# A change to a kernel

A Trainium2 kernel in Tile for eight cores. Each change is traced through the code before it is run; then its result is given, and at the end why.

## The inputs

From the reference program:

~~~python
kernel_name = 'mk_prb_d1_jaxref_r8_80b134'
~~~

The reference program's inputs, by name, type and shape, before any split over the cores:

~~~text
L0_attn_x: bfloat16 [4, 1024, 128]
L0_attn_wq: bfloat16 [128, 128]
L0_attn_bq: bfloat16 [128]
L0_attn_wk: bfloat16 [128, 128]
L0_attn_bk: bfloat16 [128]
L0_attn_wv: bfloat16 [128, 128]
L0_attn_bv: bfloat16 [128]
L0_attn_wo: bfloat16 [128, 128]
L0_attn_bo: bfloat16 [128]
L0_ffn_norm_scale: bfloat16 [128]
L0_ffn_gate_w: bfloat16 [32, 128]
L0_ffn_gate_b: bfloat16 [32]
L0_ffn_w1: bfloat16 [32, 256, 128]
L0_ffn_b1: bfloat16 [32, 256]
L0_ffn_w2: bfloat16 [32, 128, 128]
L0_ffn_b2: bfloat16 [32, 128]
~~~

## The kernel

This version passes the check below.

~~~python
import ml_dtypes
import numpy as np
from concourse import bass, mybir
F32 = mybir.dt.float32
BF = mybir.dt.bfloat16
FH = mybir.dt.float16
ALU = mybir.AluOpType
ACT = mybir.ActivationFunctionType
AXX = mybir.AxisListType.X
NEG = -1e30
ALPHA = 1.702
SCMAX = float(7 * ALPHA / (1 + np.exp(-7 * ALPHA)))
EPS = 1e-5
R8 = ("core_a", "core_b", "hbm")
LAG = 2
LWV = (1, 4, 7, 11, 15)
LNV = (6, 7, 8)
def input_shard_spec():
    return {
        "L0_attn_x": (("core_a", "core_b"), None, None),
        "L0_ffn_w1": (R8, None, None),
        "L0_ffn_w2": (R8, None, None),
        "L0_ffn_b1": (R8, None),
    }
def kernel(tc, ins, outs):
    nc = tc.nc
    V, S, G, T = nc.vector, nc.scalar, nc.gpsimd, nc.tensor
    g = lambda n: ins["L0_" + n]
    bf = ml_dtypes.bfloat16
    cst = np.zeros((128, 516), np.float32)
    cst[:, :128] = np.eye(128)
    jj, pp = np.arange(130)[None, :], np.arange(128)[:, None]
    cst[:, 128:258] = np.where(jj >= pp + 2, 0, NEG)
    cst[:, 258:388] = np.where(jj <= pp, 0, NEG)
    cst[0, 388:] = -1 / 128
    c_id = nc.inline_tensor(cst.astype(bf), "c_id")
    rk = np.zeros((2, 3, 1024), np.float32)
    for h in range(2):
        rk[h, 0, :512] = 1
        rk[h, 1, 511] = 1
        rk[h, 0, 512:] = NEG * h
        rk[h, 1, 512] = NEG * (1 - h)
        rk[h, 2, 512:] = 1
    rk = rk[:, [2, 0, 1]]
    c_rk = nc.inline_tensor(rk.reshape(6, 1024).astype(bf), "c_rk")
    c_hf = nc.inline_tensor(np.repeat(np.array([1, 0], np.float32), 128)[:, None], "c_hf")
    E = mybir.EngineType
    with tc.sbuf_pool(name="sb", bufs=1) as sb, tc.psum_pool(name="pw", bufs=3) as pw, tc.psum_pool(name="pm", bufs=1) as pm, tc.psum_pool(name="pa", bufs=1) as pa, tc.sbuf_pool(name="wk", bufs=4) as wk, tc.tile_pool(name="dr", bufs=1, space=bass.MemoryType.DRAM) as dr:
        with tc.manual_schedule(engines={E.PE, E.Activation, E.DVE}):
            t_ = lambda shape, dt, name: sb.tile(shape, dt, name=name)
            wup = t_([128, 512], BF, "wup")
            V.memset(wup[:], 0.0)
            warm = t_([128, 8], BF, "warm")
            wps = pw.tile([128, 512], F32, name="wps", tag="w")
            for i in range(9):
                T.matmul(wps[:], lhsT=wup[:, 0:128], rhs=wup[:], start=True, stop=True)
            ones1 = t_([1, 128], BF, "ones1")
            V.memset(ones1[:], 1.0)
            bcc = t_([1, 1024], BF, "bcc")
            vt = t_([128, 8, 129], BF, "vt")
            V.memset(vt[:, :, 128:129], 1.0)
            rkt = t_([128, 1024], BF, "rkt")
            onr = t_([128, 128], BF, "onr")
            V.memset(rkt[:], 0.0)
            V.memset(onr[:], 0.0)
            V.memset(onr[0:1, :], 1.0)
            hh = nc.sync.partition_id() & 1
            x = g("attn_x")[0]
            xk = t_([128, 8, 128], BF, "xk")
            cid = t_([128, 516], BF, "cid")
            wat = t_([128, 4, 128], BF, "wat")
            hf = t_([128, 1], F32, "hf")
            w1n = t_([128, 4, 2, 128], BF, "w1n")
            w2n = t_([128, 4, 128], BF, "w2n")
            ncol = t_([128, 1], BF, "ncol")
            gwn = t_([32, 128], BF, "gwn")
            nsb = t_([32, 128], BF, "nsb")
            bcol = t_([128, 2], BF, "bcol")
            gbb = t_([128, 32], BF, "gbb")
            bor = t_([1, 128], BF, "bor")
            b2n = t_([32, 128], BF, "b2n")
            wa = lambda i, n: (wat[:, i], g("attn_" + n)[:, :])
            nc.scalar.dma_start(out=cid[:], in_=c_id[:, :])
            nc.scalar.dma_start(out=w1n[:], in_=g("ffn_w1").rearrange("e (p t) h -> p e t h", t=2))
            S.copy(out=warm[:], in_=wup[:, 0:8])
            nc.scalar.dma_start(out=bcc[:], in_=g("ffn_b1").rearrange("e f -> (e f)").unsqueeze(0))
            for o, i in [(ncol[:], g("ffn_norm_scale")[:].unsqueeze(1)),
                         (gwn[:], g("ffn_gate_w")[:, :]),
                         (nsb[:], g("ffn_norm_scale")[:].partition_broadcast(32)),
                         (bcol[:, 0:1], g("attn_bq")[:].unsqueeze(1)),
                         (gbb[:], g("ffn_gate_b")[:].partition_broadcast(128)),
                         (bcol[:, 1:2], g("attn_bv")[:].unsqueeze(1))]:
                G.dma_start(out=o, in_=i)
            for o, i in [(xk[:, 0:4], x[bass.ds(hh * 512, 512), :].rearrange("(p n) d -> p n d", n=4)),
                         (w2n[:], g("ffn_w2").rearrange("e h f -> h e f")),
                         (xk[:, 4:8], x[bass.ds(512 - hh * 512, 512), :].rearrange("(p n) d -> p n d", n=4)),
                         wa(0, "wq"), wa(1, "wk"), wa(2, "wv"), wa(3, "wo"),
                         (rkt[0:3], c_rk[bass.ds(hh * 3, 3), :]),
                         (hf[:], c_hf[bass.ds(hh * 128, 128), :]),
                         (bor[:], g("attn_bo")[:].unsqueeze(0)),
                         (b2n[:], g("ffn_b2")[:, :])]:
                nc.sync.dma_start(out=o, in_=i)
            idb = cid[:, 0:128]
            cfs = cid[0:1, 388:516]
            mhalf = t_([128, 4], F32, "mhalf")
            G.memset(mhalf[:], -0.5)
            onesc = t_([128, 128], BF, "onesc")
            G.memset(onesc[:], 1.0 / 128)
            ti = t_([128, 32], F32, "ti")
            G.iota(ti[:], pattern=[[1, 32]], base=0, channel_multiplier=0, allow_small_or_imprecise_dtypes=True)
            acc = pa.tile([128, 4, 128], F32, name="acc")
            wt = pw.tile([128, 8, 128], BF, name="wt", tag="w")
            for e in range(4):
                for k in range(2):
                    T.transpose(wt[:, e * 2 + k], w1n[:, e, k], idb)
            nidb = t_([128, 128], BF, "nidb")
            V.tensor_scalar(out=nidb[:], in0=idb, scalar1=-1.0, scalar2=None, op0=ALU.mult)
            st = t_([128, 8, 6], F32, "st")
            mv = t_([128, 8, 2], F32, "mv")
            ve = t_([128, 12], F32, "ve")
            rr = t_([128, 12], F32, "rr")
            nsc = t_([128, 1], F32, "nsc")
            r12 = rr[:, 4:8]
            for a in (0, 4):
                for i in range(a, a + 4):
                    V.bn_stats(out=st[:, i], in_=xk[:, i])
                    if i > a:
                        V.bn_aggr(out=mv[:, i - 1], in_=st[:, i - 1])
                V.bn_aggr(out=mv[:, a + 3], in_=st[:, a + 3])
                if a == 0:
                    V.tensor_copy(out=nsc[:], in_=ncol[:, 0:1])
                V.tensor_scalar(out=ve[:, a * 2:a * 2 + 4], in0=mv[:, a:a + 4, 1], scalar1=EPS, scalar2=None, op0=ALU.add)
                G.tensor_tensor(out=rr[:, a * 2:a * 2 + 4], in0=ve[:, a * 2:a * 2 + 4], in1=mhalf[:], op=ALU.pow)
                if a == 0:
                    V.tensor_scalar(out=ve[:, 4:8], in0=mv[:, 0:4, 1], scalar1=1.0 + EPS, scalar2=EPS * EPS, op0=ALU.mult, op1=ALU.add)
                    G.tensor_tensor(out=r12, in0=ve[:, 4:8], in1=mhalf[:], op=ALU.pow)
            gw32 = t_([32, 128], F32, "gw32")
            gsum = t_([32, 2], F32, "gsum")
            ghl = t_([32, 2, 128], BF, "ghl")
            nb1 = t_([128, 8], F32, "nb1")
            xn = t_([128, 8, 128], BF, "xn")
            tb = t_([128, 4, 128], BF, "tb")
            o12 = t_([128, 4], F32, "o12")
            xT = t_([128, 512], BF, "xT")
            xnT = t_([128, 1024], BF, "xnT")
            tT = t_([128, 512], BF, "tT")
            waT = t_([128, 3, 128], BF, "waT")
            AW = t_([128, 2, 128], BF, "AW")
            bqk = t_([128, 1], F32, "bqk")
            mine = t_([128, 4, 3, 128], BF, "mine")
            ws = t_([128, 4, 2, 128], BF, "ws")
            W = t_([128, 4, 8, 384], BF, "W")
            def spin(tile, n):
                for _ in range(n):
                    T.matmul(tile, lhsT=wup[:, 0:128], rhs=wup[:], start=True, stop=True)
            def xn_a(i):
                S.activation(out=xn[:, i], in_=xk[:, i], func=ACT.Identity, scale=rr[:, i + i // 4 * 4:i + i // 4 * 4 + 1], bias=nb1[:, i:i + 1])
            def xn_v(i):
                V.tensor_scalar(out=xn[:, i], in0=xk[:, i], scalar1=mv[:, i, 0:1], scalar2=rr[:, i + 4:i + 5], op0=ALU.subtract, op1=ALU.mult)
            for i in range(4):
                T.matmul(acc[:, i], lhsT=xk[:, i], rhs=idb, start=True, stop=True)
            bsv = bcc[:].rearrange("p (e f t) -> p e t f", e=4, t=2)
            cp = pw.tile([128, 4, 2, 128], F32, name="cp", tag="w")
            for e in range(4):
                T.matmul(cp[:, e], lhsT=cfs, rhs=bsv[:, e], start=(e % 2 == 0), stop=False)
            wt2 = pm.tile([128, 4, 128], BF, name="wt2", tag="m")
            for e in range(4):
                T.transpose(wt2[:, e], w2n[:, e], idb)
            for u in range(2):
                S.activation(out=ws[:, u * 2:u * 2 + 2].rearrange("p e k f -> p (e k) f"), in_=wt[:, u * 4:u * 4 + 4], func=ACT.Copy, scale=nsc[:, 0:1])
            S.copy(out=mine[:, :, 2], in_=wt2[:])
            V.scalar_tensor_tensor(out=nb1[:, 0:4], in0=mv[:, 0:4, 0], scalar=-1.0, in1=rr[:, 0:4], op0=ALU.mult, op1=ALU.mult)
            for u in range(2):
                T.matmul(cp[:, u * 2:u * 2 + 2], lhsT=onesc[:], rhs=ws[:, u * 2:u * 2 + 2], start=False, stop=True)
                V.tensor_tensor(out=mine[:, u * 2:u * 2 + 2, 0], in0=ws[:, u * 2:u * 2 + 2, 0], in1=cp[:, u * 2:u * 2 + 2, 0], op=ALU.subtract)
                V.scalar_tensor_tensor(out=mine[:, u * 2:u * 2 + 2, 1], in0=ws[:, u * 2:u * 2 + 2, 1], scalar=7.0 / 128, in1=cp[:, u * 2:u * 2 + 2, 1], op0=ALU.add, op1=ALU.subtract)
            with tc.collective(replica_groups=[list(range(8))], shared_outs=[W[:]], sems=4) as cc:
                for e in range(4):
                    cc.remote_dma_broadcast_einops(W[:, e], mine[:, e].rearrange("p k f -> p (k f)"), remote_sem=cc.sems[e], repeat="R p f -> S p R f")
                for e in range(4):
                    cc.wait_inc(cc.sems[e], 16, acquire=[W[:, e]])
            for i in range(4):
                xn_a(i)
            V.tensor_tensor(out=o12[:], in0=mv[:, 0:4, 0], in1=r12, op=ALU.mult)
            V.tensor_tensor(out=gw32[:], in0=gwn[:], in1=nsb[:], op=ALU.mult)
            V.tensor_scalar(out=o12[:], in0=o12[:], scalar1=-1.0, scalar2=1.0, op0=ALU.mult, op1=ALU.add)
            V.reduce_sum(out=gsum[:, 0:1], in_=gw32[:], axis=AXX)
            for i in range(4):
                V.tensor_scalar(out=tb[:, i], in0=xk[:, i], scalar1=r12[:, i:i + 1], scalar2=o12[:, i:i + 1], op0=ALU.mult, op1=ALU.add)
                if i == 0:
                    V.scalar_tensor_tensor(out=nb1[:, 4:8], in0=mv[:, 4:8, 0], scalar=-1.0, in1=rr[:, 8:12], op0=ALU.mult, op1=ALU.mult)
                    V.tensor_scalar(out=gsum[:, 1:2], in0=gsum[:, 0:1], scalar1=1.0 / 128, scalar2=None, op0=ALU.mult)
                if i == 2:
                    V.tensor_scalar(out=gw32[:], in0=gw32[:], scalar1=gsum[:, 1:2], scalar2=None, op0=ALU.subtract)
            xn_v(4)
            V.tensor_copy(out=ghl[:, 0], in_=gw32[:])
            xn_v(5)
            V.tensor_tensor(out=ghl[:, 1], in0=gw32[:], in1=ghl[:, 0], op=ALU.subtract)
            wap = pw.tile([128, 3, 128], BF, name="wap", tag="w")
            for i in range(3):
                T.transpose(wap[:, i], wat[:, i], idb)
            aps = pw.tile([128, 512], F32, name="aps", tag="w")
            spin(aps[:], 3)
            S.copy(out=waT[:], in_=wap[:])
            xn_a(6)
            T.matmul(aps[:, 256:257], lhsT=waT[:, 1], rhs=bcol[:, 0:1], start=True, stop=True)
            T.matmul(aps[:, 0:128], lhsT=waT[:, 0], rhs=waT[:, 1], start=True, stop=True)
            T.matmul(aps[:, 128:256], lhsT=waT[:, 2], rhs=wat[:, 3], start=True, stop=True)
            S.copy(out=AW[:].rearrange("p k f -> p (k f)"), in_=aps[:, 0:256])
            xnp = pw.tile([128, 8, 128], BF, name="xnp", tag="w")
            for i in range(4):
                T.transpose(xnp[:, i], xn[:, i], idb)
            S.copy(out=xnT[:, 0:512], in_=xnp[:, 0:4].rearrange("p n f -> p (n f)"))
            xn_a(7)
            ttp = pm.tile([128, 4, 128], BF, name="ttp", tag="m")
            for i in range(4):
                T.transpose(ttp[:, i], tb[:, i], idb)
            V.tensor_copy(out=tT[:], in_=ttp[:].rearrange("p n f -> p (n f)"))
            V.tensor_copy(out=bqk[:], in_=aps[:, 256:257])
            gbf = t_([128, 32], F32, "gbf")
            V.scalar_tensor_tensor(out=gbf[:], in0=ti[:], scalar=-(2.0 ** -20), in1=gbb[:], op0=ALU.mult, op1=ALU.add)
            qp = pw.tile([128, 512], F32, name="qp", tag="w")
            spin(qp[:], 2)
            T.matmul(qp[:], lhsT=AW[:, 0], rhs=xnT[:, 0:512], start=True, stop=True)
            qT = t_([128, 512], BF, "qT")
            S.activation(out=qT[:], in_=qp[:], func=ACT.Identity, bias=bqk[:, 0:1])
            gtp = pm.tile([128, 2, 32], BF, name="gtp", tag="m")
            for k in range(2):
                T.transpose(gtp[:, k], ghl[:, k], idb[0:32, 0:32])
            gwT = t_([128, 2, 32], BF, "gwT")
            V.tensor_copy(out=gwT[:], in_=gtp[:])
            for i in range(4, 8):
                T.transpose(xnp[:, i], xn[:, i], idb)
            S.copy(out=xnT[:, 512:1024], in_=xnp[:, 4:8].rearrange("p n f -> p (n f)"))
            S.copy(out=xT[:], in_=acc[:].rearrange("p n f -> p (n f)"))
            qTo = t_([128, 512], BF, "qTo")
            V.tensor_scalar(out=qTo[:], in0=qT[:], scalar1=hf[:, 0:1], scalar2=None, op0=ALU.mult)
            cb = t_([128, 4, 8, 512], BF, "cb")
            held = {}
            rnd = lambda p: ((p % 8) // 2, p % 2 * 4, p // 8)
            lane = lambda p: V if p in LWV else G
            def lin(p):
                e, r, h = rnd(p)
                lp = pw.tile([128, 4, 256], F32, name="lp", tag="w")
                for i in range(4):
                    T.matmul(lp[:, i], lhsT=W[:, e, r + i, 128:256], rhs=tT[:, h * 256:h * 256 + 256], start=True, stop=True)
                rl = wk.tile([128, 4, 256], FH, name="rl", bufs=8)
                if p in LNV:
                    V.tensor_scalar(out=rl[:], in0=lp[:], scalar1=0.0, scalar2=14.0, op0=ALU.max, op1=ALU.min)
                else:
                    S.activation(out=rl[:], in_=lp[:], func=ACT.Relu)
                held[p] = rl
            def lcl(p):
                lc = wk.tile([128, 4, 256], BF, name="lc", bufs=13)
                V.tensor_scalar(out=lc[:], in0=held[p][:], scalar1=14.0, scalar2=-6.0, op0=ALU.min, op1=ALU.add)
                held[p] = lc
            def lwt(p):
                e, r, h = rnd(p)
                lw = wk.tile([128, 4, 256], BF, name="lw", bufs=12)
                lane(p).tensor_tensor(out=lw[:], in0=held[p][:], in1=cb[:, e, r:r + 4, h * 256:h * 256 + 256], op=ALU.mult)
                held[p] = lw
            def glu(p):
                e, r, h = rnd(p)
                gp = pw.tile([128, 4, 256], F32, name="gp", tag="w")
                for i in range(4):
                    with tc.issue_after(last_s.ins):
                        T.matmul(gp[:, i], lhsT=W[:, e, r + i, 0:128], rhs=tT[:, h * 256:h * 256 + 256], start=True, stop=True)
                sg = wk.tile([128, 4, 256], BF, name="sg")
                with tc.issue_after(last_e.ins):
                    S.activation(out=sg[:], in_=gp[:], func=ACT.Silu, scale=ALPHA)
                sc = wk.tile([128, 4, 256], BF, name="sc")
                V.tensor_scalar(out=sc[:], in0=sg[:], scalar1=SCMAX, scalar2=1.0 / ALPHA, op0=ALU.min, op1=ALU.mult)
                held[p] = held[p], sc
            def mix(p):
                lw, sc = held[p]
                u = wk.tile([128, 4, 256], BF, name="u")
                V.tensor_tensor(out=u[:], in0=sc[:], in1=lw[:], op=ALU.mult)
                held[p] = u
            def back(p):
                e, r, h = rnd(p)
                u = held.pop(p)
                for i in range(4):
                    for n in range(2):
                        T.matmul(accs[h][:, n], lhsT=u[:, i, n * 128:(n + 1) * 128], rhs=W[:, e, r + i, 256:384], start=False, stop=(p % 8 == 7 and i == 3 and n == 1))
            off = lambda m, n: 0 if m - n >= 2 else (2 if m - n == -3 else 1)
            bq = lambda s: cid[:, 128 + 2 - s:128 + 2 - s + 128]
            bk = lambda s: cid[:, 258 + s:258 + s + 128]
            mxb = t_([128, 4], BF, "mxb")
            s0s = {}
            def score(n):
                s0 = pw.tile([128, 1024], F32, name="s0", tag="w")
                ql = qT[:, n * 128:(n + 1) * 128]
                T.matmul(s0[:, 0:512], lhsT=ql, rhs=xnT[:, 0:512], start=True, stop=False)
                for m in range(4):
                    T.matmul(s0[:, m * 128:(m + 1) * 128], lhsT=idb, rhs=bq(off(m, n)), start=False, stop=(m == 3))
                T.matmul(s0[:, 512:1024], lhsT=qTo[:, n * 128:(n + 1) * 128], rhs=xnT[:, 512:1024], start=True, stop=False)
                T.matmul(s0[:, 512:1024], lhsT=rkt[:, n * 128:(n + 1) * 128], rhs=rkt[:, 512:1024], start=False, stop=True)
                s0s[n] = s0
            def rowmax(n):
                V.reduce_max(out=mxb[:, n:n + 1], in_=s0s[n][:], axis=AXX)
            lin(0)
            score(0)
            gps = pm.tile([128, 4, 32], F32, name="gps", tag="m")
            for i in range(4):
                for k in range(2):
                    T.matmul(gps[:, i], lhsT=xT[:, i * 128:(i + 1) * 128], rhs=gwT[:, k], start=(k == 0), stop=(k == 1))
            lin(1)
            score(1)
            lin(2)
            score(2)
            lin(3)
            rowmax(0)
            lg = t_([128, 4, 32], F32, "lg")
            V.tensor_tensor(out=lg[:], in0=gps[:], in1=r12.unsqueeze(2).to_broadcast([128, 4, 32]), op=ALU.mult)
            V.tensor_tensor(out=lg[:], in0=lg[:], in1=gbf[:].unsqueeze(1).to_broadcast([128, 4, 32]), op=ALU.add)
            m8 = t_([128, 4, 8], F32, "m8")
            for i in range(4):
                V.max(out=m8[:, i], in_=lg[:, i])
            ex = t_([128, 4, 32], F32, "ex")
            V.tensor_tensor(out=ex[:], in0=lg[:], in1=m8[:, :, 0:1].to_broadcast([128, 4, 32]), op=ALU.subtract)
            mk = t_([128, 4, 32], F32, "mk")
            V.tensor_tensor(out=mk[:], in0=lg[:], in1=m8[:, :, 3:4].to_broadcast([128, 4, 32]), op=ALU.is_ge)
            S.activation(out=ex[:], in_=ex[:], func=ACT.Exp)
            rowmax(1)
            V.tensor_tensor(out=ex[:], in0=ex[:], in1=mk[:], op=ALU.mult)
            lcl(0)
            zs = t_([128, 4], F32, "zs")
            V.reduce_sum(out=zs[:], in_=ex[:], axis=AXX)
            lcl(1)
            rz = t_([128, 4], F32, "rz")
            V.reciprocal(out=rz[:], in_=zs[:])
            comb = t_([128, 4, 32], BF, "comb")
            V.tensor_tensor(out=comb[:], in0=ex[:], in1=rz[:].unsqueeze(2).to_broadcast([128, 4, 32]), op=ALU.mult)
            rowmax(2)
            score(3)
            lin(4)
            ctp = pm.tile([32, 512], BF, name="ctp", tag="m")
            for i in range(4):
                T.transpose(ctp[:, i * 128:(i + 1) * 128], comb[:, i], idb)
            cT = t_([32, 512], BF, "cT")
            V.tensor_copy(out=cT[:], in_=ctp[:])
            cdr = dr.tile([32, 512], BF, name="cdr")
            nc.sync.dma_start(out=cdr[:], in_=cT[:])
            cdv = cdr[:].rearrange("(r e) t -> e r t", e=4)
            for e, a, b in [(0, 0, 2), (0, 2, 8), (1, 0, 8), (2, 0, 8), (3, 0, 8)]:
                nc.sync.dma_start(out=cb[:, e, a:b], in_=cdv[e, a:b].partition_broadcast(128))
            rowmax(3)
            lin(5)
            nmp = pm.tile([1, 512], F32, name="nmp", tag="m")
            for n in range(4):
                T.matmul(nmp[:, n * 128:(n + 1) * 128], lhsT=mxb[:, n:n + 1], rhs=nidb[:], start=True, stop=True)
            S.copy(out=rkt[0:1, 0:512], in_=nmp[:])
            lcl(2)
            lcl(3)
            pT = t_([128, 8, 512], BF, "pT")
            def prob(mm):
                sT = pw.tile([128, 2, 512], F32, name="sT", tag="w")
                for i in range(2):
                    m = mm * 2 + i
                    T.matmul(sT[:, i], lhsT=xnT[:, m * 128:(m + 1) * 128], rhs=(qT if m < 4 else qTo)[:], start=True, stop=False)
                    if m < 4:
                        for n in range(4):
                            T.matmul(sT[:, i, n * 128:(n + 1) * 128], lhsT=idb, rhs=bk(off(m, n)), start=False, stop=False)
                for i in range(2):
                    m = mm * 2 + i
                    if m < 4:
                        ls = T.matmul(sT[:, i], lhsT=onr[:], rhs=rkt[:, 0:512], start=False, stop=True)
                    else:
                        ls = T.matmul(sT[:, i], lhsT=rkt[:, 512 + (m - 4) * 128:512 + (m - 3) * 128], rhs=rkt[:, 0:512], start=False, stop=True)
                le = S.activation(out=pT[:, mm * 2:mm * 2 + 2], in_=sT[:], func=ACT.Exp, scale=128 ** -0.5)
                return ls, le
            def values(j):
                vp = pm.tile([128, 4, 128], F32, name="vp", tag="m")
                for i in range(4):
                    T.matmul(vp[:, i], lhsT=xnT[:, (j * 4 + i) * 128:(j * 4 + i + 1) * 128], rhs=AW[:, 1], start=True, stop=True)
                V.tensor_copy(out=vt[:, j * 4:j * 4 + 4, 0:128], in_=vp[:])
            for mm in range(4):
                last_s, last_e = prob(mm)
                lin(6 + mm)
                lcl(4 + mm)
                if mm >= 2:
                    values(mm - 2)
                lwt(mm)
            lcl(8)
            lcl(9)
            res = t_([128, 4, 128], F32, "res")
            G.tensor_tensor(out=res[:], in0=xk[:, 0:4], in1=xn[:, 0:4], op=ALU.add)
        rzo = t_([128, 4], F32, "rzo")
        def attn_out(n):
            op = pm.tile([128, 129], F32, name="op", tag="m")
            for m in range(8):
                T.matmul(op[:], lhsT=pT[:, m, n * 128:(n + 1) * 128], rhs=vt[:, m], start=(m == 0), stop=(m == 7))
            V.reciprocal(out=rzo[:, n:n + 1], in_=op[:, 128:129])
            V.scalar_tensor_tensor(out=res[:, n], in0=op[:, 0:128], scalar=rzo[:, n:n + 1], in1=res[:, n], op0=ALU.mult, op1=ALU.add)
        brp = pm.tile([1, 128], F32, name="brp", tag="m")
        T.matmul(brp[:], lhsT=bcol[:, 1:2], rhs=wat[:, 3], start=True, stop=False)
        T.matmul(brp[:], lhsT=ones1[:, 0:1], rhs=bor[:], start=False, stop=True)
        brw = t_([1, 128], BF, "brw")
        V.tensor_copy(out=brw[:], in_=brp[:])
        for n in range(4):
            attn_out(n)
        accs = [acc[:, 0:2], pm.tile([128, 2, 128], F32, name="accb", tag="m")[:]]
        for h in range(2):
            T.matmul(accs[h], lhsT=ones1[:], rhs=brw[:].unsqueeze(1).to_broadcast([1, 2, 128]), start=True, stop=False)
            for n in range(2):
                T.matmul(accs[h][:, n], lhsT=cT[:, (h * 2 + n) * 128:(h * 2 + n + 1) * 128], rhs=b2n[:], start=False, stop=False)
        outv = outs[0].rearrange("b s d -> (b s d)").rearrange("(r p h f) -> h p r f", r=8, p=128, h=2)
        def ship(h):
            ob = t_([128, 256], BF, f"ob{h}")
            V.tensor_tensor(out=ob[:], in0=accs[h].rearrange("p n d -> p (n d)"), in1=res[:, h * 2:h * 2 + 2].rearrange("p n d -> p (n d)"), op=ALU.add)
            every = t_([128, 8, 256], BF, f"every{h}")
            with tc.collective(replica_groups=[list(range(8))], shared_outs=[every[:]], sems=1) as cc:
                (recv,) = cc.sems
                cc.remote_dma_broadcast_einops(every[:], ob[:], remote_sem=recv, repeat="R p f -> S p R f")
                cc.wait_inc(recv, 16, acquire=[every[:]])
            nc.sync.dma_start(out=outv[h], in_=every[:])
        for p in range(4, 10):
            lwt(p)
        AH = 10
        for p in range(16 + LAG):
            if p + AH < 16:
                lin(p + AH)
                lcl(p + AH)
            if p < 16:
                glu(p)
            if p + AH < 16:
                lwt(p + AH)
            if p >= LAG:
                mix(p - LAG)
                back(p - LAG)
                if p - LAG == 7:
                    ship(0)
        ship(1)
~~~

## The check

Each version is built for the chip and then run in the instruction-level simulator with its race detector on. The run must end, and the outputs must be finite and agree with the reference within bounds. A version can fail by a data race, a semaphore race, a deadlock, NaN or inf, wrong values, a read of memory that it has not written, or a refusal by the build. The simulator fills memory that was never written with NaN and refuses most reads of bytes that still belong to an earlier tile. Tile gives a tile its slot at its first write; tiles of one tag take their slots in the order in which the code first writes them, while other ready work may be reordered; a deadlock over slots is found when the kernel is built. The race detector takes semaphore waits and drains, with what follows from them, as order. Queue order serves between TensorE's matmuls and transposes, except in the row-tile case below; on another engine it does not order a compute instruction's write after an earlier compute instruction's read, whatever the distance. It also counts as data races, when nothing orders them, two engines on one PSUM bank and 32-partition quadrant, reads included; two matmuls from different row tiles of one tiling mode into one bank and quadrant; and two Pool instructions in which different Q7 cores both read or both write the same 16 partitions, the cores being counted from each operand's start partition. A wait on an engine's compute instruction covers its earlier compute instructions. Most reads of SBUF or PSUM bytes last written under another tensor's name are refused, padding included.

## Change 1, to the kernel above

~~~diff
--- before.py
+++ after.py
@@ -13,8 +13,9 @@
 EPS = 1e-5
 R8 = ("core_a", "core_b", "hbm")
 LAG = 2
-LWV = (1, 4, 7, 11, 15)
-LNV = (6, 7, 8)
+LWV = (1, 6, 11, 15)
+LNV = ()
+TNV = (0, 1)
 def input_shard_spec():
     return {
         "L0_attn_x": (("core_a", "core_b"), None, None),
@@ -31,7 +32,6 @@
     cst[:, :128] = np.eye(128)
     jj, pp = np.arange(130)[None, :], np.arange(128)[:, None]
     cst[:, 128:258] = np.where(jj >= pp + 2, 0, NEG)
-    cst[:, 258:388] = np.where(jj <= pp, 0, NEG)
     cst[0, 388:] = -1 / 128
     c_id = nc.inline_tensor(cst.astype(bf), "c_id")
     rk = np.zeros((2, 3, 1024), np.float32)
@@ -43,7 +43,6 @@
         rk[h, 2, 512:] = 1
     rk = rk[:, [2, 0, 1]]
     c_rk = nc.inline_tensor(rk.reshape(6, 1024).astype(bf), "c_rk")
-    c_hf = nc.inline_tensor(np.repeat(np.array([1, 0], np.float32), 128)[:, None], "c_hf")
     E = mybir.EngineType
     with tc.sbuf_pool(name="sb", bufs=1) as sb, tc.psum_pool(name="pw", bufs=3) as pw, tc.psum_pool(name="pm", bufs=1) as pm, tc.psum_pool(name="pa", bufs=1) as pa, tc.sbuf_pool(name="wk", bufs=4) as wk, tc.tile_pool(name="dr", bufs=1, space=bass.MemoryType.DRAM) as dr:
         with tc.manual_schedule(engines={E.PE, E.Activation, E.DVE}):
@@ -60,16 +59,11 @@
             vt = t_([128, 8, 129], BF, "vt")
             V.memset(vt[:, :, 128:129], 1.0)
             rkt = t_([128, 1024], BF, "rkt")
-            onr = t_([128, 128], BF, "onr")
-            V.memset(rkt[:], 0.0)
-            V.memset(onr[:], 0.0)
-            V.memset(onr[0:1, :], 1.0)
             hh = nc.sync.partition_id() & 1
             x = g("attn_x")[0]
             xk = t_([128, 8, 128], BF, "xk")
             cid = t_([128, 516], BF, "cid")
             wat = t_([128, 4, 128], BF, "wat")
-            hf = t_([128, 1], F32, "hf")
             w1n = t_([128, 4, 2, 128], BF, "w1n")
             w2n = t_([128, 4, 128], BF, "w2n")
             ncol = t_([128, 1], BF, "ncol")
@@ -96,7 +90,6 @@
                          (xk[:, 4:8], x[bass.ds(512 - hh * 512, 512), :].rearrange("(p n) d -> p n d", n=4)),
                          wa(0, "wq"), wa(1, "wk"), wa(2, "wv"), wa(3, "wo"),
                          (rkt[0:3], c_rk[bass.ds(hh * 3, 3), :]),
-                         (hf[:], c_hf[bass.ds(hh * 128, 128), :]),
                          (bor[:], g("attn_bo")[:].unsqueeze(0)),
                          (b2n[:], g("ffn_b2")[:, :])]:
                 nc.sync.dma_start(out=o, in_=i)
@@ -113,8 +106,6 @@
             for e in range(4):
                 for k in range(2):
                     T.transpose(wt[:, e * 2 + k], w1n[:, e, k], idb)
-            nidb = t_([128, 128], BF, "nidb")
-            V.tensor_scalar(out=nidb[:], in0=idb, scalar1=-1.0, scalar2=None, op0=ALU.mult)
             st = t_([128, 8, 6], F32, "st")
             mv = t_([128, 8, 2], F32, "mv")
             ve = t_([128, 12], F32, "ve")
@@ -206,7 +197,7 @@
             T.matmul(aps[:, 256:257], lhsT=waT[:, 1], rhs=bcol[:, 0:1], start=True, stop=True)
             T.matmul(aps[:, 0:128], lhsT=waT[:, 0], rhs=waT[:, 1], start=True, stop=True)
             T.matmul(aps[:, 128:256], lhsT=waT[:, 2], rhs=wat[:, 3], start=True, stop=True)
-            S.copy(out=AW[:].rearrange("p k f -> p (k f)"), in_=aps[:, 0:256])
+            S.activation(out=AW[:, 0], in_=aps[:, 0:128], func=ACT.Copy, scale=0.5 ** 0.5)
             xnp = pw.tile([128, 8, 128], BF, name="xnp", tag="w")
             for i in range(4):
                 T.transpose(xnp[:, i], xn[:, i], idb)
@@ -216,7 +207,8 @@
             for i in range(4):
                 T.transpose(ttp[:, i], tb[:, i], idb)
             V.tensor_copy(out=tT[:], in_=ttp[:].rearrange("p n f -> p (n f)"))
-            V.tensor_copy(out=bqk[:], in_=aps[:, 256:257])
+            V.tensor_scalar(out=bqk[:], in0=aps[:, 256:257], scalar1=0.5 ** 0.5, scalar2=None, op0=ALU.mult)
+            V.tensor_copy(out=AW[:, 1], in_=aps[:, 128:256])
             gbf = t_([128, 32], F32, "gbf")
             V.scalar_tensor_tensor(out=gbf[:], in0=ti[:], scalar=-(2.0 ** -20), in1=gbb[:], op0=ALU.mult, op1=ALU.add)
             qp = pw.tile([128, 512], F32, name="qp", tag="w")
@@ -233,8 +225,6 @@
                 T.transpose(xnp[:, i], xn[:, i], idb)
             S.copy(out=xnT[:, 512:1024], in_=xnp[:, 4:8].rearrange("p n f -> p (n f)"))
             S.copy(out=xT[:], in_=acc[:].rearrange("p n f -> p (n f)"))
-            qTo = t_([128, 512], BF, "qTo")
-            V.tensor_scalar(out=qTo[:], in0=qT[:], scalar1=hf[:, 0:1], scalar2=None, op0=ALU.mult)
             cb = t_([128, 4, 8, 512], BF, "cb")
             held = {}
             rnd = lambda p: ((p % 8) // 2, p % 2 * 4, p // 8)
@@ -244,14 +234,14 @@
                 lp = pw.tile([128, 4, 256], F32, name="lp", tag="w")
                 for i in range(4):
                     T.matmul(lp[:, i], lhsT=W[:, e, r + i, 128:256], rhs=tT[:, h * 256:h * 256 + 256], start=True, stop=True)
-                rl = wk.tile([128, 4, 256], FH, name="rl", bufs=8)
+                rl = wk.tile([128, 4, 256], FH, name="rl", bufs=6)
                 if p in LNV:
                     V.tensor_scalar(out=rl[:], in0=lp[:], scalar1=0.0, scalar2=14.0, op0=ALU.max, op1=ALU.min)
                 else:
                     S.activation(out=rl[:], in_=lp[:], func=ACT.Relu)
                 held[p] = rl
             def lcl(p):
-                lc = wk.tile([128, 4, 256], BF, name="lc", bufs=13)
+                lc = wk.tile([128, 4, 256], BF, name="lc", bufs=10)
                 V.tensor_scalar(out=lc[:], in0=held[p][:], scalar1=14.0, scalar2=-6.0, op0=ALU.min, op1=ALU.add)
                 held[p] = lc
             def lwt(p):
@@ -284,8 +274,8 @@
                         T.matmul(accs[h][:, n], lhsT=u[:, i, n * 128:(n + 1) * 128], rhs=W[:, e, r + i, 256:384], start=False, stop=(p % 8 == 7 and i == 3 and n == 1))
             off = lambda m, n: 0 if m - n >= 2 else (2 if m - n == -3 else 1)
             bq = lambda s: cid[:, 128 + 2 - s:128 + 2 - s + 128]
-            bk = lambda s: cid[:, 258 + s:258 + s + 128]
-            mxb = t_([128, 4], BF, "mxb")
+            mx = t_([128, 8], F32, "mx")
+            P = t_([128, 4, 1024], BF, "P")
             s0s = {}
             def score(n):
                 s0 = pw.tile([128, 1024], F32, name="s0", tag="w")
@@ -293,11 +283,15 @@
                 T.matmul(s0[:, 0:512], lhsT=ql, rhs=xnT[:, 0:512], start=True, stop=False)
                 for m in range(4):
                     T.matmul(s0[:, m * 128:(m + 1) * 128], lhsT=idb, rhs=bq(off(m, n)), start=False, stop=(m == 3))
-                T.matmul(s0[:, 512:1024], lhsT=qTo[:, n * 128:(n + 1) * 128], rhs=xnT[:, 512:1024], start=True, stop=False)
-                T.matmul(s0[:, 512:1024], lhsT=rkt[:, n * 128:(n + 1) * 128], rhs=rkt[:, 512:1024], start=False, stop=True)
+                T.matmul(s0[:, 512:1024], lhsT=ql, rhs=xnT[:, 512:1024], start=True, stop=False)
                 s0s[n] = s0
+                return T.matmul(s0[:, 512:1024], lhsT=rkt[:, n * 128:(n + 1) * 128], rhs=rkt[:, 512:1024], start=False, stop=True)
             def rowmax(n):
-                V.reduce_max(out=mxb[:, n:n + 1], in_=s0s[n][:], axis=AXX)
+                V.reduce_max(out=mx[:, n:n + 1], in_=s0s[n][:], axis=AXX)
+            def negmax(n):
+                V.tensor_scalar(out=mx[:, n + 4:n + 5], in0=mx[:, n:n + 1], scalar1=-0.125, scalar2=None, op0=ALU.mult)
+            def prob(n):
+                return S.activation(out=P[:, n], in_=s0s[n][:], func=ACT.Exp, scale=0.125, bias=mx[:, n + 4:n + 5])
             lin(0)
             score(0)
             gps = pm.tile([128, 4, 32], F32, name="gps", tag="m")
@@ -307,9 +301,6 @@
             lin(1)
             score(1)
             lin(2)
-            score(2)
-            lin(3)
-            rowmax(0)
             lg = t_([128, 4, 32], F32, "lg")
             V.tensor_tensor(out=lg[:], in0=gps[:], in1=r12.unsqueeze(2).to_broadcast([128, 4, 32]), op=ALU.mult)
             V.tensor_tensor(out=lg[:], in0=lg[:], in1=gbf[:].unsqueeze(1).to_broadcast([128, 4, 32]), op=ALU.add)
@@ -320,78 +311,80 @@
             V.tensor_tensor(out=ex[:], in0=lg[:], in1=m8[:, :, 0:1].to_broadcast([128, 4, 32]), op=ALU.subtract)
             mk = t_([128, 4, 32], F32, "mk")
             V.tensor_tensor(out=mk[:], in0=lg[:], in1=m8[:, :, 3:4].to_broadcast([128, 4, 32]), op=ALU.is_ge)
+            rowmax(0)
             S.activation(out=ex[:], in_=ex[:], func=ACT.Exp)
-            rowmax(1)
+            lin(3)
             V.tensor_tensor(out=ex[:], in0=ex[:], in1=mk[:], op=ALU.mult)
-            lcl(0)
+            negmax(0)
+            prob(0)
             zs = t_([128, 4], F32, "zs")
             V.reduce_sum(out=zs[:], in_=ex[:], axis=AXX)
-            lcl(1)
+            lcl(0)
             rz = t_([128, 4], F32, "rz")
             V.reciprocal(out=rz[:], in_=zs[:])
             comb = t_([128, 4, 32], BF, "comb")
             V.tensor_tensor(out=comb[:], in0=ex[:], in1=rz[:].unsqueeze(2).to_broadcast([128, 4, 32]), op=ALU.mult)
-            rowmax(2)
-            score(3)
-            lin(4)
+            rowmax(1)
             ctp = pm.tile([32, 512], BF, name="ctp", tag="m")
+            score(2)
             for i in range(4):
                 T.transpose(ctp[:, i * 128:(i + 1) * 128], comb[:, i], idb)
             cT = t_([32, 512], BF, "cT")
+            negmax(1)
             V.tensor_copy(out=cT[:], in_=ctp[:])
+            prob(1)
             cdr = dr.tile([32, 512], BF, name="cdr")
             nc.sync.dma_start(out=cdr[:], in_=cT[:])
             cdv = cdr[:].rearrange("(r e) t -> e r t", e=4)
-            for e, a, b in [(0, 0, 2), (0, 2, 8), (1, 0, 8), (2, 0, 8), (3, 0, 8)]:
+            for e, a, b in [(0, 0, 4), (0, 4, 8), (1, 0, 8), (2, 0, 8), (3, 0, 8)]:
                 nc.sync.dma_start(out=cb[:, e, a:b], in_=cdv[e, a:b].partition_broadcast(128))
+            lin(4)
+            last_s = score(3)
+            rowmax(2)
+            lcl(1)
+            negmax(2)
+            prob(2)
+            lcl(2)
             rowmax(3)
-            lin(5)
-            nmp = pm.tile([1, 512], F32, name="nmp", tag="m")
-            for n in range(4):
-                T.matmul(nmp[:, n * 128:(n + 1) * 128], lhsT=mxb[:, n:n + 1], rhs=nidb[:], start=True, stop=True)
-            S.copy(out=rkt[0:1, 0:512], in_=nmp[:])
-            lcl(2)
             lcl(3)
-            pT = t_([128, 8, 512], BF, "pT")
-            def prob(mm):
-                sT = pw.tile([128, 2, 512], F32, name="sT", tag="w")
-                for i in range(2):
-                    m = mm * 2 + i
-                    T.matmul(sT[:, i], lhsT=xnT[:, m * 128:(m + 1) * 128], rhs=(qT if m < 4 else qTo)[:], start=True, stop=False)
-                    if m < 4:
-                        for n in range(4):
-                            T.matmul(sT[:, i, n * 128:(n + 1) * 128], lhsT=idb, rhs=bk(off(m, n)), start=False, stop=False)
-                for i in range(2):
-                    m = mm * 2 + i
-                    if m < 4:
-                        ls = T.matmul(sT[:, i], lhsT=onr[:], rhs=rkt[:, 0:512], start=False, stop=True)
-                    else:
-                        ls = T.matmul(sT[:, i], lhsT=rkt[:, 512 + (m - 4) * 128:512 + (m - 3) * 128], rhs=rkt[:, 0:512], start=False, stop=True)
-                le = S.activation(out=pT[:, mm * 2:mm * 2 + 2], in_=sT[:], func=ACT.Exp, scale=128 ** -0.5)
-                return ls, le
-            def values(j):
-                vp = pm.tile([128, 4, 128], F32, name="vp", tag="m")
-                for i in range(4):
-                    T.matmul(vp[:, i], lhsT=xnT[:, (j * 4 + i) * 128:(j * 4 + i + 1) * 128], rhs=AW[:, 1], start=True, stop=True)
-                V.tensor_copy(out=vt[:, j * 4:j * 4 + 4, 0:128], in_=vp[:])
-            for mm in range(4):
-                last_s, last_e = prob(mm)
-                lin(6 + mm)
-                lcl(4 + mm)
-                if mm >= 2:
-                    values(mm - 2)
-                lwt(mm)
-            lcl(8)
-            lcl(9)
+            negmax(3)
+            last_e = prob(3)
             res = t_([128, 4, 128], F32, "res")
             G.tensor_tensor(out=res[:], in0=xk[:, 0:4], in1=xn[:, 0:4], op=ALU.add)
         rzo = t_([128, 4], F32, "rzo")
+        pT = t_([128, 4, 8, 128], BF, "pT")
+        def values(j):
+            vp = pm.tile([128, 4, 128], F32, name="vp", tag="m")
+            for i in range(4):
+                T.matmul(vp[:, i], lhsT=xnT[:, (j * 4 + i) * 128:(j * 4 + i + 1) * 128], rhs=AW[:, 1], start=True, stop=True)
+            V.tensor_copy(out=vt[:, j * 4:j * 4 + 4, 0:128], in_=vp[:])
+        def turn(n):
+            pp = pm.tile([128, 8, 128], BF, name="pp", tag="m")
+            for m in range(8):
+                T.transpose(pp[:, m], P[:, n, m * 128:(m + 1) * 128], idb)
+            (V if n in TNV else S).__getattribute__("tensor_copy" if n in TNV else "copy")(out=pT[:, n], in_=pp[:])
         def attn_out(n):
             op = pm.tile([128, 129], F32, name="op", tag="m")
             for m in range(8):
-                T.matmul(op[:], lhsT=pT[:, m, n * 128:(n + 1) * 128], rhs=vt[:, m], start=(m == 0), stop=(m == 7))
+                T.matmul(op[:], lhsT=pT[:, n, m], rhs=vt[:, m], start=(m == 0), stop=(m == 7))
             V.reciprocal(out=rzo[:, n:n + 1], in_=op[:, 128:129])
             V.scalar_tensor_tensor(out=res[:, n], in0=op[:, 0:128], scalar=rzo[:, n:n + 1], in1=res[:, n], op0=ALU.mult, op1=ALU.add)
+        lin(5)
+        lcl(4)
+        values(0)
+        values(1)
+        lin(6)
+        lcl(5)
+        lcl(6)
+        lwt(0)
+        lwt(1)
+        turn(0)
+        lwt(2)
+        turn(1)
+        lwt(3)
+        turn(2)
+        lwt(4)
+        turn(3)
         brp = pm.tile([1, 128], F32, name="brp", tag="m")
         T.matmul(brp[:], lhsT=bcol[:, 1:2], rhs=wat[:, 3], start=True, stop=False)
         T.matmul(brp[:], lhsT=ones1[:, 0:1], rhs=bor[:], start=False, stop=True)
@@ -414,9 +407,9 @@
                 cc.remote_dma_broadcast_einops(every[:], ob[:], remote_sem=recv, repeat="R p f -> S p R f")
                 cc.wait_inc(recv, 16, acquire=[every[:]])
             nc.sync.dma_start(out=outv[h], in_=every[:])
-        for p in range(4, 10):
-            lwt(p)
-        AH = 10
+        AH = 7
+        lwt(5)
+        lwt(6)
         for p in range(16 + LAG):
             if p + AH < 16:
                 lin(p + AH)
~~~

### Trace

1. The diff, hunk by hunk.
- `LWV`, `LNV`, `TNV`: engine choice for weights, relu and the new copies.
- `cst` columns 258:388 keep zeros; `c_hf` goes.
- `onr` and its two memsets go, and so does `V.memset(rkt[:], 0.0)`; the tile `hf` and its DMA go.
- `nidb` goes.
- `AW` is filled by two instructions: S for `AW[:, 0]` with scale 0.7071, V for `AW[:, 1]`; `bqk` is scaled on V.
- `qTo` goes.
- `rl` bufs 8 to 6, `lc` bufs 13 to 10.
- `bk`, `mxb` go; `mx` [128,8] F32 and `P` [128,4,1024] BF come.
- `score` uses `ql` for the second half and returns its last matmul; `negmax` and a new `prob(n)` come.
- The order of lin, score, lcl, rowmax changes on tags "w" and "m"; the first `cb` DMA split becomes 0:4 and 4:8.
- `nmp`, `sT` and the old `prob` go; `values` moves out of the manual block; `turn` with `pp` on tag "m" comes; `pT` becomes [128,4,8,128].
- `AH` 10 to 7, with lwt(0..6) ahead of the loop.

2. Removed names. Is any still read? `hf` was read by the `qTo` line only, `nidb` by `nmp` only, `onr` and `bk` by the old `prob` only, and `mxb` by `rowmax` and `nmp`. All those readers are gone. The zero columns 258:388 are read by nobody: `bq(s)` covers 128+2-s to 256+2-s, at most 258. This closes.

3. Slots of "w" (three of two banks each). lin(0) takes A, score(0) B, lin(1) C, score(1) A once relu 0 has read, lin(2) C, lin(3) C after relu 2. score(2) takes C after relu 3. lin(4) takes B, which `prob(0)` frees; `prob(0)` stands earlier and waits for `negmax(0)`, itself after `rowmax(0)`. score(3) takes A after `prob(1)`, which is written before it. lin(5) finds a slot from relu 4 or `prob(2)`. No instruction waits for a later one on its own queue.

4. Slots of "m" (one). `gps` is last read by the first `lg` line, before `ctp`; `ctp` is last read by the `cT` copy; then vp twice, pp four times, `brp`, `op` four times, `accb`. Each predecessor's reader stands before the next first write. `pp` takes 8*128*2 = 2048 bytes, one bank.

5. Rings in `wk`. `rl` with 6: lin(6) needs `rl` 0 free, and lcl(0) stands before. `lc` with 10: lcl(0..6) take 7, and in the loop lcl(10) at p=3 needs `lc` 0, read by lwt(0) long before. `lw` with 12: at trip p, lwt(p+7) stands while `mix(p-2)` comes after it, so 10 are live at p=2 and p=8. At p=8 the last is lwt(15). `AH`=7 covers 7..15 through p=0..8. No cycle.

6. Scale. With `AW[:, 0]` and `bqk` both times 0.7071 and exp scale 0.125, the product is 0.08839, which is 128 ** -0.5. `negmax` multiplies by -0.125, matching the scale. The Q bias and the K side remain consistent.

7. Engine legality. `S.activation` with PSUM input and a [128,1] F32 SBUF bias is ordinary; `TNV` picks V for 0 and 1 and S for 2 and 3, both able to read PSUM. `aps` is read by S and V in one bank; the same tensor is involved, so a dependency is recorded and the reads are serialised. `last_s` and `last_e` are both instructions returned by score(3) and prob(3), assigned before `glu` reads `.ins`.

8. Space. `P` adds 8192 bytes per partition; `rl` and `lc` give back 2*2048 + 3*2048 = 10240, and `qTo`, `onr` and `nidb` more. The sum shrinks.

9. Who writes `rkt`? The tile is still `rkt = t_([128, 1024], BF, "rkt")`. The writers in the new version: `(rkt[0:3], c_rk[bass.ds(hh * 3, 3), :])`, a DMA to partitions 0, 1 and 2. The memset of all 128 partitions is removed, and so is `S.copy(out=rkt[0:1, 0:512], ...)`. No other line writes it.

10. Who reads it? Does the new `score` narrow the operand to three partitions? The line is `return T.matmul(s0[:, 512:1024], lhsT=rkt[:, n * 128:(n + 1) * 128], rhs=rkt[:, 512:1024], start=False, stop=True)`. Both operands start at partition 0 and cover all 128 partitions, so K = 128. For n=0 the lhsT is `rkt[:, 0:128]`, partitions 3 to 127 included; for n=3 it is `rkt[:, 384:512]`. Those 125 partitions were never written. The Trainium skill (TensorE: Matmul & The Clock Gate) gives a matmul as `lhsT.T @ rhs`, so every contraction row enters every sum.

11. Could another line close this? The contraction does not skip rows, and the pool `sb` places `rkt` in its own bytes. Zero rows once made these products vanish; with NaN fill they do not. The read happens in score(0), before any output exists, on every core and every schedule. If carried on, `s0[:, 512:1024]` would be NaN, then `P`, `res` and the output.

12. Weighing. The slot orders, rings, scaling and removed names hold. One fault is certain on all schedules: the first matmul on `rkt` in score(0) reads partitions 3..127 that nobody writes. The NaN in PSUM is its consequence, so the forecast names the unwritten read, with NaN as the nearest other label.

Verdict before the run: it reads memory that it has not written, or goes out of bounds (chance of passing: 3 in 100).

### Result

The version read memory that it had not written, or went out of bounds.

~~~text
concourse.bass_interp.WorkerFailure: Worker process crashed during simulation: 1 (exit code 1), 2 (exit code 1), 3 (exit code 1), 4 (exit code 1), 5 (exit code 1), 6 (exit code 1), 7 (exit code 1), 8 (exit code 1)
Worker 1 raised RuntimeError: Attempt to read data for sbuf tensor rkt_131 (id: 11) accessed memory that's partially uninitialized
(The other workers' errors are in this exception's `raised`, and on stderr.)
~~~

## Trying a fix

Steps 9 to 11 of the trace already found this fault: the message's `rkt_131` is the tile whose partitions 3 to 127 lost their memset while `score` still contracts over all 128. A repair must zero those rows or leave them out. Slicing both operands to `0:3` keeps the memset removed, as the change intends.

~~~diff
--- before.py
+++ after.py
@@ -286,5 +286,5 @@
                 T.matmul(s0[:, 512:1024], lhsT=ql, rhs=xnT[:, 512:1024], start=True, stop=False)
                 s0s[n] = s0
-                return T.matmul(s0[:, 512:1024], lhsT=rkt[:, n * 128:(n + 1) * 128], rhs=rkt[:, 512:1024], start=False, stop=True)
+                return T.matmul(s0[:, 512:1024], lhsT=rkt[0:3, n * 128:(n + 1) * 128], rhs=rkt[0:3, 512:1024], start=False, stop=True)
             def rowmax(n):
                 V.reduce_max(out=mx[:, n:n + 1], in_=s0s[n][:], axis=AXX)
~~~

The DMA writes all 1024 columns of partitions 0 to 2, and the mask matmul now reads only those; the omitted rows contributed zero before. The contraction of 3 follows one of 128 in the same bank, a mix that `cp` and `brp` already use. Row 0 is zero in the left operand, and rows 1 and 2 add each mask once. The remaining risk is a hidden fault in the new softmax or in the slot order; both appear sound. Chance of passing: 87 in 100.

The patched version passed the check.

The run confirms that cutting both operands to `rkt[0:3]` removes the read of unwritten rows, and it shows no second fault behind it in the check; the patched version was not run on a chip. The patch cures the fault: the matmul now contracts over exactly the rows that the DMA fills. It adds no instruction and gives up no part of the change. Zeroing the whole tile before that DMA would be the other place to mend.

## Why change 1 failed

The deciding rule, that unwritten memory may as a rule not be read, comes from the check. The Trainium skill (TensorE: Matmul & The Clock Gate) gives the result as `lhsT.T @ rhs`, a sum over every partition of both operands. Before the change, `V.memset(rkt[:], 0.0)` made the padding rows written and harmless. On a chip (not run) those rows would hold leftover bytes whose products enter the scores of the second half of the keys, so those scores are wrong unless the products happen to sum to zero.

The trace in hindsight. The forecast was right, and for the true cause. Steps 9 and 10 decided it: step 9 listed the writers left for `rkt`, and step 10 tested whether the operands had been narrowed and found them 128 partitions high.

The recounts hold: 128 - 3 = 125 rows; 10 live `lw` tiles against 12; 4 * 1024 * 2 = 8192 bytes for `P` against 10240 given back; 0.7071 * 0.125 = 0.0884 = 128 ** -0.5.

One detail is false: step 2 counts `rowmax` among the readers of `mxb` and says that those readers are gone. `rowmax` wrote `mxb`, the `nmp` matmuls read it, and `rowmax` stays with `mx` as its output. The step's conclusion holds, since no line of the new version names `mxb`.

The patched version differs from the failing one only in the two operand slices of one matmul, and it passes the check. That settles, for the checker, the doubts about slots, rings, scale and removed names in steps 2 to 8. No step rested on left-out lines.

To carry over. When a change deletes a memset beside other retired setup, list the tile's remaining writers and compare the partitions and columns they fill with every remaining read of the tile; a matmul over a padded contraction reads the zero rows too.
